# A change to a kernel

A Trainium2 kernel in raw Bass. Each change is traced through the code before it is run; then its result is given, and at the end why.

## The inputs

From the reference program:

~~~python
kernel_name = 'mk_xattn_ffn_d1_seqx_r8_02c0a2'
~~~

The reference program's inputs, by name, type and shape:

~~~text
x: float32 [4, 256, 128]
ctx_512: float32 [4, 64, 64]
L0_xattn_Wk: float32 [128, 128]
L0_xattn_bk: float32 [128]
L0_xattn_Wq: float32 [128, 128]
L0_xattn_bq: float32 [128]
L0_xattn_Wv: float32 [128, 128]
L0_xattn_bv: float32 [128]
L0_xattn_Wck: float32 [64, 128]
L0_xattn_bck: float32 [128]
L0_xattn_Wcq: float32 [128, 128]
L0_xattn_bcq: float32 [128]
L0_xattn_Wcv: float32 [64, 128]
L0_xattn_bcv: float32 [128]
L0_xattn_Wp: float32 [128, 128]
L0_xattn_bp: float32 [128]
L0_ffn_Wr: float32 [128, 32]
L0_ffn_br: float32 [32]
L0_ffn_Wg_s: float32 [128, 64]
L0_ffn_bg_s: float32 [64]
L0_ffn_Wu_s: float32 [128, 64]
L0_ffn_bu_s: float32 [64]
L0_ffn_Wd_s: float32 [64, 128]
L0_ffn_bd_s: float32 [128]
L0_ffn_Wg: float32 [32, 128, 64]
L0_ffn_bg: float32 [32, 64]
L0_ffn_Wu: float32 [32, 128, 64]
L0_ffn_bu: float32 [32, 64]
L0_ffn_Wd: float32 [32, 64, 128]
L0_ffn_bd: float32 [32, 128]
~~~

## The kernel

This version passes the check below. Parts that the changes do not touch are left out, as marked.

~~~python
from contextlib import ExitStack
import concourse.bass as bass
from concourse import mybir
F32 = mybir.dt.float32
F32R = mybir.dt.float32r
BF16 = mybir.dt.bfloat16
ACT = mybir.ActivationFunctionType
ALU = mybir.AluOpType
AX = mybir.AxisListType
P = 128
BATCH, SEQ, C = 4, 256, 128
CTX, CTX_C = 64, 64
HEADS, D = 16, 8
GROUP = 4
GROUPS = HEADS // GROUP
STEPS = BATCH * GROUPS
TOKENS = BATCH * SEQ
CTX_KEYS = BATCH * CTX
TILES = TOKENS // P
CHUNK = 512
CHUNKS = TOKENS // CHUNK
# ... lines 22 to 28 left out
EXPERTS, TOP, INNER = 32, 8, 64
SPREADS = 4
SPREAD_UNITS = 4
PAIRS = EXPERTS // 2
UNITS = PAIRS + 1
SHARED = PAIRS
# ... lines 35 to 40 stand in the diff
ORDER = ((1, BIAS_K), (0, BIAS_Q), (2, BIAS_CQ))
LEAD = 6
LAST = 4
WORK = ([(u, c) for c in range(CHUNKS) for u in range(LEAD)]
        + [(u, c) for u in range(LEAD, UNITS - LAST) for c in range(CHUNKS)]
        + [(u, c) for c in range(CHUNKS) for u in range(UNITS - LAST, UNITS)])
ITEMS = len(WORK)
assert WORK[-1][0] == SHARED
SLOTS = 6
ROUND_STEP = STEPS - SLOTS
LAST_USE = {u: max(n for n, e in enumerate(WORK) if e[0] == u) for u in range(UNITS)}
FIRST_USE = {u: min(n for n, e in enumerate(WORK) if e[0] == u) for u in range(UNITS)}
SPLIT_AT = {LAST_USE[u - SLOTS] + 4: u for u in range(SLOTS, UNITS)}
CHUNK_DONE = [max(n for n, e in enumerate(WORK) if e[1] == c) for c in range(CHUNKS)]
assert all(n < FIRST_USE[u] for n, u in SPLIT_AT.items()) and len(SPLIT_AT) == UNITS - SLOTS
B_NAT0, B_NATC, B_NAT1, B_ST, B_OUT, B_MISC = 0, 1, 2, 4, 6, 7
B_MAX = B_NAT1 + 1
B_GATE, B_UP, B_WIDE = 0, 2, 4
B_QKC, B_VALUE, B_BIAS, B_CK = 4, 7, 2, 3
B_CV = B_OUT
FIRST_BATCHES = 2
def build(nc, x, ctx, w, out):
    with ExitStack() as stack:
        def sb(name, shape, dt=F32, until=None):
            return (until or stack).enter_context(nc.sbuf_tensor(name, shape, dt))
        def sem(name):
            return stack.enter_context(nc.semaphore(name))
        psum = stack.enter_context(nc.psum_tensor("psum", [P, 8, CHUNK], F32))
# ... lines 69 to 72 left out
        fill = sb("fill", [P, CHUNK], BF16)
        minus_half = sb("minus_half", [P, TILES])
        head_mask = sb("head_mask", [P, GROUP])
        spread = sb("spread", [P, PAIRS, P], F32R)
# ... lines 77 to 96 left out
        stats = sb("stats", [P, TILES, 6])
# ... lines 98 to 101 left out
        x1 = sb("x1", [P, TILES, C])
        xT_hi = sb("xT_hi", [P, TOKENS], F32R)
        xT_lo = sb("xT_lo", [P, TOKENS], F32R)
        ctxT = sb("ctxT", [CTX_C, BATCH, 2, CTX])
        value = sb("value", [P, TILES, HEADS, D + 1])
        cvalue = sb("cvalue", [P, BATCH, HEADS // 2, 32 + D + 1])
        row_max = sb("row_max", [P, 2, 4, GROUP], F32R)
        probs = sb("probs", [P, 2, 4, CHUNK])
        o_sb = sb("o_sb", [P, 2, CHUNK])
        r_den = sb("r_den", [P, 16])
        o_norm = sb("o_norm", [P, 2, 4 * PART])
        y_nat = sb("y_nat", [P, 2, 2, C])
        yT_hi = sb("yT_hi", [P, SEQ], F32R)
        yT_lo = sb("yT_lo", [P, SEQ], F32R)
        x2_norm = sb("x2_norm", [P, 2, C])
# ... lines 117 to 122 stand in the diff
        r_top = sb("r_top", [P, 2])
        route = sb("route", [P, 2, 2, P])
        routeT = sb("routeT", [P, TOKENS], F32R)
        with ExitStack() as attention:
            queries = sb("queries", [P, 2, BATCH, 2, SEQ], F32R, until=attention)
# ... lines 128 to 132 left out
            ckey_blocks = sb("ckey_blocks", [P, GROUPS, BATCH, GROUP, CTX], F32R, until=attention)
            ckey_rows = sb("ckey_rows", [P, GROUPS, CTX_KEYS], F32R, until=attention)
            spread_f = sb("spread_f", [P, SPREAD_UNITS, P], until=attention)
        gate = sb("gate", [P, 3, CHUNK])
        gated = sb("gated", [P, 3, CHUNK])
        hid = sb("hid", [P, 3, CHUNK])
# ... lines 139 to 156 left out
        in_ffn = [sem(f"in_ffn{k}") for k in range(SLOTS)]
# ... lines 158 to 179 left out
        v_chain = sem("v_chain")
# ... lines 181 to 196 left out
        fill_set = sem("fill_set")
        have_neg_mean = sem("have_neg_mean")
        max_done = sem("max_done")
        normalized = sem("normalized")
# ... lines 201 to 203 left out
        x2_normed = sem("x2_normed")
        x2T_split = sem("x2T_split")
# ... lines 206 to 211 stand in the diff
        hid_lo_done = sem("hid_lo_done")
        last_hid = sem("last_hid")
# ... lines 214 to 225 left out
        exp_done = sem("exp_done")
        o_copied = sem("o_copied")
# ... lines 228 to 233 stand in the diff
        last_hi = sem("last_hi")
        ffnT_copied = sem("ffnT_copied")
# ... lines 236 to 255 left out
        m_wide = sem("m_wide")
# ... lines 257 to 262 left out
        def bank(n, cols=CHUNK):
            return psum[:, n, 0:cols]
# ... lines 265 to 267 left out
        TAIL = ("y_turn", "project", "x2_turn", "router")
        tail_at = {0: [("x_pair", FIRST_BATCHES)]}
        for b in range(FIRST_BATCHES, BATCH):
            tail_at[2 * b - 3] = [("keys_queries", b)]
# ... lines 272 to 301 stand in the diff
        def projected(b, n, half):
            if n == 0:
                return keys[:, half, tokens(b)]
            return queries[:, half, b, n - 1, :]
        def product_bank(b, n):
            if b < FIRST_BATCHES:
                return bank(B_QKC + n, SEQ)
            half = n % 2
            return psum[:, B_MISC, SEQ * half:SEQ * (half + 1)]
# ... lines 311 to 316 stand in the diff
            return hid_lo_done, VECTOR_LO.index(n) + 1
        def routed(n):
            return sum(u != SHARED for u, _ in WORK[:n])
        def rows_of(n):
            return slice(INNER if WORK[n][0] == SHARED else 0, P)
        HALF = CHUNK // 2
        HALVES = (slice(0, HALF), slice(HALF, CHUNK))
# ... lines 324 to 368 left out
        def load_unit(sp, u):
            slot = u % SLOTS
            if u >= SLOTS:
                sp.wait_ge(ffn_lo, u - SLOTS + 1)
            if u == SHARED:
                sp.dma_start(w_ffn[:, slot, 0, 0:INNER], w["Wg_s"]).then_inc(in_ffn[slot], 16)
                sp.dma_start(w_ffn[:, slot, 0, INNER:P], w["Wu_s"]).then_inc(in_ffn[slot], 16)
                sp.dma_start(w_ffn[INNER:P, slot, 2, :], w["Wd_s"]).then_inc(in_ffn[slot], 16)
                return
            for n, name in enumerate(("Wg", "Wu")):
                sp.dma_start(w_ffn[:, slot, n, :].rearrange("h (e i) -> h e i", e=2),
                             w[name][2 * u:2 * u + 2].rearrange("e h i -> h e i")).then_inc(in_ffn[slot], 16)
            sp.dma_start(w_ffn[:, slot, 2, :],
                         w["Wd"][2 * u:2 * u + 2].rearrange("e i h -> (e i) h")).then_inc(in_ffn[slot], 16)
        @block.sync
        def _(sp):
# ... lines 385 to 397 left out
            for n, name in enumerate(("bv", "bcv")):
                sp.dma_start(b_wide[:, n, :], row(w[name]).to_broadcast([P, C])).then_inc(in_wide, 16)
# ... lines 400 to 418 left out
            sp.dma_start(b_down[0:EXPERTS, :], w["bd"]).then_inc(in_down_bias, 16)
            sp.dma_start(b_down[EXPERTS:2 * EXPERTS, :], w["bd"]).then_inc(in_down_bias, 16)
            sp.dma_start(b_down[2 * EXPERTS:2 * EXPERTS + 1, :], row(w["bd_s"])).then_inc(in_down_bias, 16)
            sp.dma_start(b_wide[:, 2, :], row(w["bp"]).to_broadcast([P, C])).then_inc(in_bp, 16)
            sp.dma_start(b_r[:, :], row(w["br"]).to_broadcast([P, EXPERTS])).then_inc(in_router, 16)
# ... lines 424 to 434 left out
        def _(pool):
            chained = [0]
            def chain(ins):
                chained[0] += 1
                ins.then_inc(g_chain, 1)
                pool.wait_ge(g_chain, chained[0])
# ... lines 441 to 478 left out
            def expand_ctx(g):
                pool.wait_ge(placed_ck[g], 48)
                for j in range(GROUP):
                    blocks, rows, mine = ckey_block(g, j)
                    pool.tensor_tensor(blocks, rows, mine.unsqueeze(2).to_broadcast([ROWS, BATCH, CTX]),
                                       ALU.mult).then_inc(pool_ckey_blocks_set, 1)
# ... lines 485 to 488 left out
            def add_bp(b):
                for t in (2 * b, 2 * b + 1):
                    ins = pool.tensor_tensor(x_sb[:, t, :], x_sb[:, t, :], b_wide[:, 2, :], ALU.add)
# ... lines 492 to 505 left out
            def split_unit(u):
                k = u % SLOTS
                pool.wait_ge(ffn_rounded, u + 1)
                ins = pool.tensor_tensor(w_ffn_lo[:, k, :, :], w_ffn[:, k, :, :], w_ffn_hi[:, k, :, :].bitcast(F32),
                                         ALU.subtract).then_inc(ffn_lo, 1)
            def add_y(i):
                b, g = divmod(i, GROUPS)
                pool.wait_ge(normalized, i + 1)
                if g == 0 and b >= 2:
                    pool.wait_ge(t_y, b - 1)
                pool.tensor_tensor(y_nat[:, b % 2, :, PART * g:PART * (g + 1)],
                                   o_norm[:, i % 2, 0:2 * PART].rearrange("p (t c) -> p t c", t=2),
                                   o_norm[:, i % 2, 2 * PART:4 * PART].rearrange("p (t c) -> p t c", t=2),
                                   ALU.add).then_inc(y_added, 1)
            def tail(name, b):
                if name == "project":
                    pool.wait_ge(var2_ready, b + 1)
                    pool.tensor_tensor(rstd[:, 2 * b:2 * b + 2], var_eps[:, 2 * b:2 * b + 2], minus_half[:, 0:2],
                                       ALU.pow).then_inc(have_rstd, 1)
                    pool.wait_ge(x2_normed, 2 * b + 2)
            for i in range(STEPS):
# ... lines 527 to 536 left out
                for name, b in tail_at.get(i, ()):
                    tail(name, b)
                if i == 0:
# ... lines 540 to 542 left out
                    chain(pool.memset(route[:, :, :, :], 0.0))
                    pool.memset(route[:, :, :, 2 * EXPERTS:2 * EXPERTS + 1], 1.0).then_inc(zeroed, 1)
# ... lines 545 to 548 left out
                    add_bp(i // 2 - 1)
                if i < BATCH:
# ... lines 551 to 560 stand in the diff
                    pool.wait_ge(m_down, n - 2)
# ... lines 562 to 568 stand in the diff
                split_unit(u)
            lower_half(POOL_LO[-1])
        @block.scalar
        def _(act):
# ... lines 573 to 594 left out
            act.copy(ctxT[:, :, 1, :], psum[0:CTX_C, B_VALUE, 0:CTX_KEYS]
                     .rearrange("p (b k) -> p b k", b=BATCH)).then_inc(have_ctxT2, 1)
# ... lines 597 to 627 left out
            def shift(i):
                b, g = divmod(i, GROUPS)
                act.wait_ge(t_max, i + 1)
                act.copy(query_rows[SHIFT_ROW:ROWS, b % 2, g, :, :],
                         psum[0:GROUP, B_MAX, :].rearrange("p (s n) -> p s n", s=2)).then_inc(shift_placed, 1)
            def exps(i, parts):
                if i >= 2:
                    act.wait_ge(m_out, i - 1)
                for c in parts:
                    act.wait_ge(m_st, 4 * i + c + 1)
                    act.activation(probs[:, i % 2, c, :], bank(B_ST + c % 2), ACT.Exp,
                                   scale=SCALE).then_inc(exp_done, 1)
            def copy_out(i):
                act.wait_ge(m_out, i + 1)
                if i >= 2:
                    act.wait_ge(t_out, i - 1)
                act.copy(o_sb[:, i % 2, :], bank(B_OUT)).then_inc(o_copied, 1)
            def round_unit(u):
                k = u % SLOTS
                act.wait_ge(in_ffn[k], 48 * (u // SLOTS + 1))
                if u >= SLOTS:
                    act.wait_ge(m_down, LAST_USE[u - SLOTS] + 1)
                act.copy(w_ffn_hi[:, k, :, :], w_ffn[:, k, :, :]).then_inc(ffn_rounded, 1)
            def tail(name, b):
                if name == "x_pair":
                    act.wait_ge(t_x, b + 1)
                    copy_hi(xT_hi[:, CHUNK:TOKENS], bank(B_MISC), xT_rounded)
                if name == "keys_queries":
                    round_qkc(b, 0)
                    round_qkc(b, 1)
                if name == "cross_values":
                    act.wait_ge(m_v, b + 1)
                    round_qkc(b, 2)
                if name == "y_turn":
                    act.wait_ge(t_y, b + 1)
                    copy_hi(yT_hi[:, :], bank(B_MISC, SEQ), yT_rounded)
                if name == "x2_turn":
                    act.wait_ge(t_x2, b + 1)
                    copy_hi(xT_hi[:, tokens(b)], bank(B_MISC, SEQ), x2T_rounded)
                if name == "route_turn":
                    act.wait_ge(t_route, b + 1)
                    act.copy(routeT[:, tokens(b)], bank(B_MISC, SEQ)).then_inc(routeT_ready, 1)
            def tail_rest(name, b):
                if name == "router":
                    act.wait_ge(logits_ready, b + 1)
                    act.activation(exp_neg[:, :, :], logits[:, :, :], ACT.Exp, scale=-1.0).then_inc(exp_neg_ready, 1)
            def norm(t):
                act.activation(x1[:, t, :], x_sb[:, t, :], ACT.Identity, scale=rstd[:, t:t + 1],
                               bias=neg_mean[:, t:t + 1]).then_inc(x_normed, 1)
# ... lines 677 to 683 stand in the diff
                    for t in range(*NORM_GROUPS[2]):
                        norm(t)
                if i + 1 < STEPS:
                    shift(i + 1)
                exps(i, (1,))
                if i + 3 < STEPS:
# ... lines 690 to 697 left out
                if ROUND_STEP <= i < ROUND_STEP + SLOTS:
                    round_unit(i - ROUND_STEP)
                if i % 2 and 0 <= i // 2 - 3 < SPREADS:
                    k = i // 2 - 3
                    act.wait_ge(have_spread, k + 1)
                    act.copy(spread[:, SPREAD_UNITS * k:SPREAD_UNITS * (k + 1), :],
                             spread_f[:, :, :]).then_inc(spread_copied, 1)
                exps(i, (2, 3))
                for name, b in tail_at.get(i, ()):
                    tail(name, b)
                if i:
                    copy_out(i - 1)
                for name, b in tail_at.get(i, ()):
                    tail_rest(name, b)
# ... lines 712 to 724 stand in the diff
                    act.wait_ge(*keys_of(BATCH - 2 + k, g))
                    act.wait_ge(placed_q[k][g], 96)
            for g in range(GROUPS):
# ... lines 728 to 737 stand in the diff
                        else:
                            act.wait_ge(gated_done, routed(n - 2))
                    of = slice(0, INNER if u == SHARED else P)
# ... lines 741 to 746 stand in the diff
                    if n >= 4:
                        act.wait_ge(m_down, n - 3)
                    act.copy(hid_hi[rows_of(n - 1), (n - 1) % 3, :],
                             hid[rows_of(n - 1), (n - 1) % 3, :]).then_inc(hid_rounded, 1)
                left_over(n, "B")
                left_over(n, "C")
                if n in SPLIT_AT:
                    round_unit(SPLIT_AT[n])
                if n == CHUNK_DONE[0] + 3:
                    act.wait_ge(m_down, CHUNK_DONE[0] + 1)
                    act.copy(ffnT[:, :], bank(6)).then_inc(ffnT_copied, 1)
# ... lines 758 to 765 left out
            for part in HALVES:
                act.copy(ffnT[:, part], bank(7)[:, part]).then_inc(ffnT_copied, 1)
        @block.vector
        def _(dve):
            chained = [0]
            def chain(ins):
                chained[0] += 1
                ins.then_inc(v_chain, 1)
                dve.wait_ge(v_chain, chained[0])
            def norm_stats(src, tiles, done):
# ... lines 776 to 781 left out
                dve.tensor_scalar(var_eps[:, tiles], moments[:, tiles, 1], LN_EPS, None, ALU.add).then_inc(done, 1)
# ... lines 783 to 787 left out
            def norm(k):
                dve.wait_ge(have_rstd, k + 1)
                for t in range(*NORM_GROUPS[k]):
                    dve.tensor_scalar(x1[:, t, :], x_sb[:, t, :], moments[:, t, 0:1], rstd[:, t:t + 1],
                                      ALU.subtract, ALU.mult).then_inc(x_normed, 1)
            def expand(i):
# ... lines 794 to 797 left out
                for j in (0, 1):
                    blocks, rows, mine = key_block(i, j)
                    dve.tensor_scalar(blocks, rows, mine, None, ALU.mult).then_inc(v_blocks_set, 1)
            def expand_ctx(g):
                dve.wait_ge(placed_ck[g], 48)
                for j in (0, 1):
                    blocks, rows, mine = ckey_block(g, j)
                    dve.tensor_scalar(blocks, rows, mine, None, ALU.mult).then_inc(v_ckey_blocks_set, 1)
# ... lines 806 to 808 left out
            dve.memset(fill[:, :], 0.0).then_inc(fill_set, 1)
# ... lines 810 to 814 left out
            dve.tensor_tensor(head_mask[:, :], head_mask[:, :], ident[:, SHIFT_ROW:ROWS], ALU.add).then_inc(have_mask, 1)
# ... lines 816 to 822 left out
            def value_add(dst, src, which, done):
                dve.tensor_tensor(dst, src, which, ALU.add).then_inc(done, 1)
# ... lines 825 to 827 left out
            def split_qkc(b, n):
                bias = ORDER[n][1]
                dve.wait_ge(qkc_rounded, 3 * b + max(n, b >= FIRST_BATCHES) + 1)
                dve.scalar_tensor_tensor(out=projected(b, n, 1), in0=product_bank(b, n),
                                         scalar=bias_cols[:, bias:bias + 1],
                                         in1=projected(b, n, 0).bitcast(F32),
                                         op0=ALU.add, op1=ALU.subtract).then_inc(qkc_split, 1)
# ... lines 835 to 846 left out
            dve.tensor_copy(bias_cols[:, BIAS_Q:BIAS_ROWS],
                            bank(B_BIAS, 4)).then_inc(have_bias_cols, 1)
# ... lines 849 to 852 left out
            dve.scalar_tensor_tensor(out=ckeys[:, 1, :], in0=bank(B_CK, CTX_KEYS),
                                     scalar=bias_cols[:, BIAS_CK:BIAS_CK + 1], in1=ckeys[:, 0, :].bitcast(F32),
                                     op0=ALU.add, op1=ALU.subtract).then_inc(ck_split, 1)
# ... lines 856 to 873 left out
            def maxima(i, outputs=-1):
                to = row_max[:, i % 2, :, :]
# ... lines 876 to 888 left out
                for name, b in between_at.get(i - 2, ()):
                    long_part(name, b)
# ... lines 891 to 901 left out
                if outputs >= 0:
                    normalize(outputs)
# ... lines 904 to 910 stand in the diff
                    dve.wait_ge(y_added, i - 1)
                dve.tensor_tensor(o_norm[:, i % 2, :].rearrange("p (j d) -> p j d", d=D), turned[:, :, 0:D],
                                  r_den[:, :].unsqueeze(2).to_broadcast([P, 16, D]), ALU.mult)\
                   .then_inc(normalized, 1)
            def tail(name, b):
                mine = slice(2 * b, 2 * b + 2)
                if name == "x_pair":
                    dve.wait_ge(xT_rounded, b + 1)
                    lo_half(xT_lo[:, CHUNK:TOKENS], bank(B_MISC), xT_hi[:, CHUNK:TOKENS], xT_split)
                if name == "keys_queries":
                    split_qkc(b, 0)
                    split_qkc(b, 1)
                if name == "cross_values":
                    split_qkc(b, 2)
                    values(b)
                if name == "y_turn":
                    dve.wait_ge(yT_rounded, b + 1)
                    lo_half(yT_lo[:, :], bank(B_MISC, SEQ), yT_hi[:, :], yT_split)
                if name == "project":
                    dve.wait_ge(m_proj, b + 1)
                    dve.wait_ge(have_x_bp, b + 1)
                    dve.tensor_tensor(x1[:, mine, :], bank(B_MISC, SEQ).rearrange("p (t c) -> p t c", t=2),
                                      x_sb[:, mine, :], ALU.add).then_inc(x1_ready, 1)
                if name == "x2_turn":
                    dve.wait_ge(x2T_rounded, b + 1)
                    lo_half(xT_lo[:, tokens(b)], bank(B_MISC, SEQ), xT_hi[:, tokens(b)],
                            x2T_split)
                if name == "router":
                    dve.wait_ge(m_router, b + 1)
                    dve.tensor_tensor(logits[:, :, :], bank(B_MISC, 2 * EXPERTS).rearrange("p (t e) -> p t e", t=2),
                                      b_r[:, :].unsqueeze(1).to_broadcast([P, 2, EXPERTS]),
                                      ALU.add).then_inc(logits_ready, 1)
            def tail_rest(name, b):
                mine = slice(2 * b, 2 * b + 2)
# ... lines 945 to 959 stand in the diff
                    dve.wait_ge(have_rstd, len(NORM_GROUPS) + b + 1)
                    for t in range(2):
# ... lines 962 to 967 stand in the diff
                                             in1=affinity[:, :, :], op0=ALU.is_lt, op1=ALU.mult)
                    chain(dve.tensor_scalar(top_sum[:, :], top_sum[:, :], 1e-9, None, ALU.add))
                    chain(dve.reciprocal(r_top[:, :], top_sum[:, :]))
                    chain(dve.tensor_tensor(affinity[:, :, :], affinity[:, :, :],
                                            r_top[:, :].unsqueeze(2).to_broadcast([P, 2, EXPERTS]), ALU.mult))
                    if b >= 2:
                        dve.wait_ge(t_route, b - 1)
                    if b == 0:
                        dve.wait_ge(zeroed, 4)
                    to = route[:, b % 2, :, :]
                    chain(dve.tensor_copy(to[:, :, 0:EXPERTS].bitcast(F32R), affinity[:, :, :]))
                    dve.tensor_tensor(to[:, :, EXPERTS:2 * EXPERTS], affinity[:, :, :], to[:, :, 0:EXPERTS],
                                      ALU.subtract).then_inc(route_ready, 1)
            dve.wait_ge(t_ffn_bias, 1)
            dve.tensor_copy(bias_cols[:, 0:2 * UNITS],
                            psum[:, B_BIAS, GROUP:GROUP + 2 * UNITS]).then_inc(have_ffn_bias, 1)
# ... lines 984 to 991 left out
            dve.scalar_tensor_tensor(out=neg_mean[:, rest], in0=moments[:, rest, 0], scalar=-1.0, in1=rstd[:, rest],
                                     op0=ALU.mult, op1=ALU.mult).then_inc(have_neg_mean, 1)
# ... lines 994 to 998 left out
            for i in range(STEPS):
                if i + 3 < STEPS:
                    expand(i + 3)
# ... lines 1002 to 1014 stand in the diff
                    tail(name, b)
# ... lines 1016 to 1022 left out
            def residual(c, part, turned, done):
                first = (CHUNK * c + part.start) // P
                tiles = slice(first, first + (part.stop - part.start) // P)
                dve.wait_ge(t_ffn, done)
# ... lines 1027 to 1043 stand in the diff
                k, rows = n % 3, rows_of(n)
# ... lines 1045 to 1052 stand in the diff
                    dve.wait_ge(gate_done, n + 1)
# ... lines 1054 to 1061 stand in the diff
                    dve.wait_ge(hid_rounded, n - 2)
                    dve.wait_ge(*lo_done(n - 3))
                if u != SHARED:
                    dve.wait_ge(m_wide, routed(n + 1))
                    dve.wait_ge(gated_done, routed(n + 1))
                    dve.tensor_tensor(hid[:, n % 3, :], gated[:, n % 3, :], bank(B_WIDE + n % 2),
                                      ALU.mult).then_inc(hid_done, 1)
                else:
                    for h, part in enumerate((slice(0, CHUNK),) if n < LAST_ITEM else HALVES):
                        dve.wait_ge(gate_done, n + 1 + h)
                        dve.scalar_tensor_tensor(out=hid[INNER:P, n % 3, part],
                                                 in0=psum[INNER:P, B_GATE + n % 2, part],
                                                 scalar=bias_cols[INNER:P, BIAS_UP + u:BIAS_UP + u + 1],
                                                 in1=gate[INNER:P, n % 3, part], op0=ALU.add, op1=ALU.mult
                                                 ).then_inc(hid_done if n < LAST_ITEM else last_hid, 1)
                left_over(n, "C")
# ... lines 1078 to 1094 left out
        def _(pe):
            misc_read = []
            def take_misc(reader, count):
                if misc_read:
                    pe.wait_ge(*misc_read.pop())
                if reader:
                    misc_read.append((reader, count))
# ... lines 1102 to 1112 left out
            def project(b):
# ... lines 1114 to 1140 left out
            pe.wait_ge(fill_set, 1)
# ... lines 1142 to 1156 left out
            pe.transpose(bank(B_BIAS, 4), qkc_bias[:, :], ident[0:4, 0:4]).then_inc(t_bias, 1)
# ... lines 1158 to 1171 left out
            def natural(i, output=-1):
# ... lines 1173 to 1191 left out
                def tile_1():
# ... lines 1193 to 1195 left out
                    masked(bank(B_MAX), 1, 1).then_inc(m_nat, 1)
                masked(bank(B_NAT0), 0, 0).then_inc(m_nat, 1)
# ... lines 1198 to 1227 left out
            def scores(i, c):
# ... lines 1229 to 1233 left out
                to = B_ST + c % 2
# ... lines 1235 to 1249 left out
            def attend_self(i):
                b, g = divmod(i, GROUPS)
                if i:
                    pe.wait_ge(o_copied, i)
                else:
                    pe.wait_ge(have_cvalue, 2)
                pe.wait_ge(have_value, b + 1)
                pe.wait_ge(selected, 2 * i + 1)
                for j in range(GROUP):
                    pe.matmul(psum[32 * j:32 * j + D + 1, B_OUT, 0:SEQ], value[:, 2 * b, GROUP * g + j, :],
                              probs[:, i % 2, j // 2, SEQ * (j % 2):SEQ * (j % 2 + 1)], start=True, stop=False,
                              skip_group_check=True)
                pe.wait_ge(selected, 2 * i + 2)
                for j in range(GROUP):
                    pe.matmul(psum[32 * j:32 * j + D + 1, B_OUT, P:SEQ], value[:, 2 * b + 1, GROUP * g + j, :],
                              probs[:, i % 2, 2, P * j:P * (j + 1)], start=False, stop=True, skip_group_check=True)
            def attend_context(i):
                b, g = divmod(i, GROUPS)
                pe.wait_ge(exp_done, 4 * i + 4)
                for j in range(2):
                    ins = pe.matmul(psum[64 * j:64 * j + 32 + D + 1, B_OUT, SEQ:2 * SEQ],
                                    cvalue[:, b, 2 * g + j, :], probs[:, i % 2, 3, SEQ * j:SEQ * (j + 1)],
                                    start=False, stop=True, skip_group_check=True)
# ... lines 1273 to 1281 stand in the diff
                reader = {"x_pair": xT_split, "keys_queries": qkc_split, "cross_values": have_value, "y_turn": yT_split, "project": x1_ready,
                          "x2_turn": x2T_split, "router": logits_ready,
                          "route_turn": routeT_ready}[name]
                take_misc(reader, 3 * b + 2 if name == "keys_queries" else b + 1)
                if name == "x_pair":
                    pe.wait_ge(x_normed, TILES)
                    for k in range(2 * b, TILES):
                        ins = pe.transpose(psum[:, B_MISC, P * (k % 4):P * (k % 4 + 1)], x1[:, k, :], ident[:, :])
# ... lines 1290 to 1328 left out
            project(1)
            turn_max(0)
            natural(1)
            for i in range(STEPS):
# ... lines 1333 to 1338 left out
                if i + 1 < STEPS:
                    turn_max(i + 1)
                if i + 2 < STEPS:
                    natural(i + 2, i - 2)
                    scores(i, 2)
# ... lines 1344 to 1349 stand in the diff
                for name, b in tail_at.get(i, ()):
# ... lines 1351 to 1369 stand in the diff
                cols = slice(c * CHUNK, (c + 1) * CHUNK)
# ... lines 1371 to 1373 left out
                if n >= 2:
                    pe.wait_ge(gate_done, n - 1)
                    if WORK[n - 2][0] == SHARED:
# ... lines 1377 to 1382 stand in the diff
                    u, c = WORK[n]
                    k = u % SLOTS
                    cols = slice(c * CHUNK, (c + 1) * CHUNK)
                    if n < LAST_ITEM:
                        project_gate(n)
                    left_over(n, "A")
                    if u != SHARED:
                        if n >= 2:
                            pe.wait_ge(gated_done, routed(n - 1))
# ... lines 1392 to 1404 stand in the diff
                    m = n - 2
                    u, c = WORK[m]
                    k = u % SLOTS
                    cols = slice(c * CHUNK, (c + 1) * CHUNK)
                    y = bank(6 + c)
                    rows = rows_of(m)
# ... lines 1411 to 1416 stand in the diff
                        pe.wait_ge(*lo_done(m))
                        product3(y, w_ffn_hi[rows, k, 2, :], w_ffn_lo[rows, k, 2, :], hid_hi[rows, m % 3, :],
                                 hid_lo[rows, m % 3, :], start=False, stop=u == UNITS - 1).then_inc(m_down, 1)
                    else:
                        for h, part in enumerate(HALVES):
                            pe.wait_ge(last_lo, h + 1)
# ... lines 1423 to 1428 stand in the diff
            for h, part in enumerate(HALVES):
                turn_ffn(pe, part, bank(h), 2 + h)
# ... lines 1431 to 1451 left out
~~~

## The check

Each version is built for the chip and then run in the instruction-level simulator with its race detector on. The run must end, and the outputs must be finite and agree with the reference within bounds. A version can fail by a data race, a semaphore race, a deadlock, NaN or inf, wrong values, a read of memory that it has not written, or a refusal by the build. The simulator fills memory that was never written with NaN and refuses most reads of bytes that still belong to an earlier tile.

## Change 1, to the kernel above

~~~diff
--- before.py
+++ after.py
@@ -35,6 +35,7 @@
 SCALE = float(1.0 / D ** 0.5)
 LN_EPS = 1e-5
 MASKED = -1e30
+TINY = 1.37e-30
 BIAS_GATE, BIAS_UP = 0, UNITS
 BIAS_Q, BIAS_K, BIAS_CQ, BIAS_CK = range(2 * UNITS, 2 * UNITS + 4)
 BIAS_ROWS = 2 * UNITS + 4
@@ -117,6 +118,8 @@
         logits = sb("logits", [P, 2, EXPERTS])
         exp_neg = sb("exp_neg", [P, 2, EXPERTS])
         affinity = sb("affinity", [P, 2, EXPERTS])
+        r_logits = sb("r_logits", [P, 2, EXPERTS])
+        silu_table = sb("silu_table", [P, 1])
         top = sb("top", [P, 2, TOP])
         not_top = sb("not_top", [P, 2, EXPERTS])
         top_sum = sb("top_sum", [P, 2])
@@ -206,6 +209,7 @@
         w_r_split = sem("w_r_split")
         b_down_split = sem("b_down_split")
         logits_ready = sem("logits_ready")
+        logits_guarded = sem("logits_guarded")
         route_ready = sem("route_ready")
         gated_done = sem("gated_done")
         hid_done = sem("hid_done")
@@ -228,6 +232,7 @@
         yT_rounded = sem("yT_rounded")
         x2T_rounded = sem("x2T_rounded")
         exp_neg_ready = sem("exp_neg_ready")
+        silu_ready = sem("silu_ready")
         routeT_ready = sem("routeT_ready")
         gate_done = sem("gate_done")
         hid_rounded = sem("hid_rounded")
@@ -272,30 +277,41 @@
             tail_at[2 * b - 2] = [("cross_values", b)]
         late_at = {}
         between_at = {}
-        for b in range(BATCH - 1):
+        for b in range(BATCH - 2):
             for n, name in enumerate(TAIL):
                 tail_at.setdefault(4 * b + 6 + n, []).append((name, b))
             between_at[4 * b + 8] = [("norm", b)]
-            late_at[4 * b + 11] = [("route_turn", b)]
-        beside = {(0, "A"): ("attend", STEPS - 1),
-                  (0, "B"): ("turn_out", STEPS - 2),
-                  (1, "A"): ("x2_turn", BATCH - 2),
-                  (1, "B"): ("router", BATCH - 2),
-                  (1, "C"): ("turn_out", STEPS - 1),
-                  (2, "A"): ("y_turn", BATCH - 1),
-                  (2, "B"): ("project", BATCH - 1),
-                  (3, "A"): ("route_turn", BATCH - 2),
-                  (4, "A"): ("x2_turn", BATCH - 1),
-                  (4, "B"): ("router", BATCH - 1),
-                  (6, "A"): ("route_turn", BATCH - 1)}
-        v_beside = {(0, "B"): ("norm", BATCH - 2),
-                    (1, "C"): ("router", BATCH - 2),
-                    (2, "A"): ("weights", BATCH - 2),
-                    (2, "C"): ("project", BATCH - 1),
-                    (3, "B"): ("norm", BATCH - 1),
-                    (4, "C"): ("router", BATCH - 1),
-                    (5, "A"): ("weights", BATCH - 1)}
-        assert max(beside) <= (LEAD, "A")
+        late_at[11] = [("route_turn", 0)]
+        late_at[STEPS - 3] = [("y_turn", 2)]
+        tail_at[STEPS - 2] = [("project", 2)]
+        between_at[STEPS - 1] = [("norm", 2)]
+        tail_at[STEPS - 1] = [("x2_turn", 2), ("route_turn", 1)]
+        pe_beside = {(0, "A"): [("attend", STEPS - 1), ("turn_out", STEPS - 2), ("router", 2)],
+                     (0, "B"): [("turn_out", STEPS - 1)],
+                     (1, "B"): [("y_turn", 3)],
+                     (2, "C"): [("project", 3)],
+                     (3, "C"): [("route_turn", 2)],
+                     (4, "A"): [("x2_turn", 3)],
+                     (4, "C"): [("router", 3)],
+                     (LEAD, "B"): [("route_turn", 3)]}
+        act_beside = {(0, "B"): [("router", 2)],
+                      (1, "B"): [("y_turn", 3)],
+                      (4, "A"): [("x2_turn", 3)],
+                      (3, "C"): [("route_turn", 2)],
+                      (5, "A"): [("router", 3)],
+                      (LEAD, "A"): [("route_turn", 3)]}
+        v_beside = {(0, "A"): [("turn_out", STEPS - 2), ("router", 2)],
+                    (0, "B"): [("turn_out", STEPS - 1)],
+                    (1, "B"): [("top", 2)],
+                    (2, "A"): [("y_turn", 3)],
+                    (2, "B"): [("weights", 2)],
+                    (3, "A"): [("project", 3), ("stats", 3)],
+                    (3, "B"): [("norm", 3)],
+                    (4, "A"): [("x2_turn", 3)],
+                    (5, "A"): [("router", 3)],
+                    (5, "B"): [("top", 3)],
+                    (5, "C"): [("weights", 3)]}
+        RSTD_ITEM = 2
         LAST_ITEM = ITEMS - 1
         POOL_LO = [*range(8), LAST_ITEM - 2]
         VECTOR_LO = [n for n in range(LAST_ITEM) if n not in POOL_LO]
@@ -311,6 +327,8 @@
         def value_bank(b):
             half = b >= FIRST_BATCHES
             return psum[:, B_VALUE, SEQ * half:SEQ * (half + 1)]
+        def turned_bank(i):
+            return {STEPS - 2: B_ST + 1, STEPS - 1: B_OUT}.get(i, B_MISC)
         def lo_done(n):
             if n in POOL_LO:
                 return pool_lo_done, POOL_LO.index(n) + 1
@@ -551,10 +569,11 @@
                     pass
                 elif i % 2 and i // 2 - 2 < SPREADS:
                     make_spread(i // 2 - 2)
-                if ROUND_STEP <= i < ROUND_STEP + SLOTS:
+                if ROUND_STEP <= i < STEPS - 1:
                     split_unit(i - ROUND_STEP)
             add_y(STEPS - 2)
             add_y(STEPS - 1)
+            split_unit(SLOTS - 1)
             def lower_half(n):
                 pool.wait_ge(hid_rounded, n + 1)
                 if n >= 3:
@@ -562,7 +581,7 @@
                 pool.tensor_tensor(hid_lo[:, n % 3, :], hid[:, n % 3, :], hid_hi[:, n % 3, :].bitcast(F32),
                                    ALU.subtract).then_inc(pool_lo_done, 1)
             for n in POOL_LO[:-1]:
-                if ("project", BATCH - 1) in [beside.get((n, slot)) for slot in "ABC"]:
+                if n == RSTD_ITEM:
                     tail("project", BATCH - 1)
                 lower_half(n)
             for u in range(SLOTS, UNITS):
@@ -677,7 +696,7 @@
             shift(0)
             expand_ctx(1)
             expand(2)
-            for i in range(STEPS):
+            for i in range(STEPS - 2):
                 exps(i, (0,))
                 if i == 0:
                     act.wait_ge(have_neg_mean, 1)
@@ -712,13 +731,26 @@
                 for name, b in late_at.get(i, ()):
                     tail(name, b)
             def left_over(n, slot):
-                name, b = beside.get((n, slot), ("", 0))
-                if name == "attend":
-                    copy_out(b)
-                tail(name, b)
-                name, b = v_beside.get((n, slot), ("", 0))
-                if name == "router":
-                    tail_rest(name, b)
+                for name, b in act_beside.get((n, slot), ()):
+                    if name == "router":
+                        act.wait_ge(logits_guarded, b - 1)
+                        act.activation(exp_neg[:, :, :], logits[:, :, :], ACT.Silu).then_inc(silu_ready, 1)
+                    else:
+                        tail(name, b)
+            i = STEPS - 2
+            exps(i, (0,))
+            shift(i + 1)
+            exps(i, (1,))
+            copy_out(i - 1)
+            exps(i, (2, 3))
+            i = STEPS - 1
+            exps(i, (0, 1))
+            round_unit(SLOTS - 2)
+            copy_out(i - 1)
+            exps(i, (2, 3))
+            for name, b in tail_at[i]:
+                if name == "x2_turn":
+                    tail(name, b)
             act.wait_ge(have_ffn_bias, 1)
             for k in range(2):
                 for g in range(GROUPS):
@@ -728,10 +760,15 @@
                 act.wait_ge(placed_ck[g], 48)
             for g in range(1, GROUPS):
                 act.wait_ge(pool_placed_k[g], 48)
+            act.wait_ge(fill_set, 1)
+            act.activation(silu_table[:, :], fill[:, 0:1], ACT.Silu)
+            copy_out(i)
             for n in range(ITEMS + 1):
                 if n < ITEMS:
                     u, _ = WORK[n]
                     act.wait_ge(m_gate, n + 1)
+                    if n == 1:
+                        round_unit(SLOTS - 1)
                     if n >= 3:
                         if WORK[n - 3][0] == SHARED:
                             act.wait_ge(hid_done, n - 2)
@@ -741,6 +778,8 @@
                     for part in (slice(0, CHUNK),) if n < LAST_ITEM else HALVES:
                         act.activation(gate[rows_of(n), n % 3, part], psum[of, B_GATE + n % 2, part], ACT.Silu,
                                        bias=bias_cols[of, BIAS_GATE + u:BIAS_GATE + u + 1]).then_inc(gate_done, 1)
+                if n == 0:
+                    tail("route_turn", 1)
                 left_over(n, "A")
                 if 1 <= n <= LAST_ITEM:
                     act.wait_ge(hid_done, n)
@@ -904,7 +943,7 @@
                 dve.wait_ge(m_nat, 3 * i + 3)
                 tile_1()
             def normalize(i):
-                turned = bank(B_MISC).rearrange("p (j d) -> p j d", d=32)
+                turned = bank(turned_bank(i)).rearrange("p (j d) -> p j d", d=32)
                 dve.wait_ge(t_out, i + 1)
                 chain(dve.reciprocal(r_den[:, :].unsqueeze(2), turned[:, :, D:D + 1]))
                 if i >= 2:
@@ -945,15 +984,22 @@
                 if name == "project":
                     dve.wait_ge(x1_ready, b + 1)
                     norm_stats(x1, mine, var2_ready)
-                if name == "router":
+                if name == "router" and b >= 2:
+                    dve.wait_ge(logits_ready, b + 1)
+                    dve.tensor_scalar(logits[:, :, :], logits[:, :, :], TINY, None, ALU.add).then_inc(logits_guarded, 1)
+                    dve.wait_ge(logits_guarded, b - 1)
+                    chain(dve.reciprocal(r_logits[:, :, :], logits[:, :, :]))
+                if name == "router" and b < 2:
                     dve.wait_ge(exp_neg_ready, b + 1)
                     chain(dve.tensor_scalar(exp_neg[:, :, :], exp_neg[:, :, :], 1.0, None, ALU.add))
                     chain(dve.reciprocal(affinity[:, :, :], exp_neg[:, :, :]))
-                    for t in range(2):
-                        ins = dve.max(top[:, t, :], affinity[:, t, :])
-                    chain(ins)
-                    for t in range(2):
-                        dve.match_replace(not_top[:, t, :], top[:, t, :], affinity[:, t, :], -1.0)
+                    best_of()
+            def best_of():
+                for t in range(2):
+                    ins = dve.max(top[:, t, :], affinity[:, t, :])
+                chain(ins)
+                for t in range(2):
+                    dve.match_replace(not_top[:, t, :], top[:, t, :], affinity[:, t, :], -1.0)
             def long_part(name, b):
                 mine = slice(2 * b, 2 * b + 2)
                 if name == "norm":
@@ -962,6 +1008,10 @@
                         k = 2 * b + t
                         dve.tensor_scalar(x2_norm[:, t, :], x1[:, k, :], moments[:, k, 0:1], rstd[:, k:k + 1],
                                           ALU.subtract, ALU.mult).then_inc(x2_normed, 1)
+                if name == "top":
+                    dve.wait_ge(silu_ready, b - 1)
+                    chain(dve.tensor_tensor(affinity[:, :, :], exp_neg[:, :, :], r_logits[:, :, :], ALU.mult))
+                    best_of()
                 if name == "weights":
                     chain(dve.tensor_reduce(top_sum[:, :], top[:, :, :], AX.X, ALU.add))
                     dve.scalar_tensor_tensor(out=affinity[:, :, :], in0=not_top[:, :, :], scalar=0.0,
@@ -1002,13 +1052,15 @@
                 if i + 2 < STEPS:
                     maxima(i + 2, i - 2)
                 else:
-                    normalize(i - 2)
+                    if i == STEPS - 2:
+                        long_part("weights", 1)
                     for name, b in between_at.get(i, ()):
                         long_part(name, b)
+                    normalize(i - 2)
                 for name, b in tail_at.get(i, ()):
                     tail(name, b)
-                if ("router", (i - 10) // 4) in tail_at.get(i - 1, ()):
-                    long_part("weights", (i - 10) // 4)
+                if ("router", 0) in tail_at.get(i - 1, ()):
+                    long_part("weights", 0)
                 for name, b in tail_at.get(i, ()):
                     tail_rest(name, b)
                 for name, b in late_at.get(i, ()):
@@ -1027,17 +1079,17 @@
                 dve.tensor_tensor(result[:, tiles, :], turned.rearrange("p (t h) -> p t h", h=C),
                                   x1[:, tiles, :], ALU.add).then_inc(result_ready, 1)
             def left_over(n, slot):
-                name, b = v_beside.get((n, slot), ("", 0))
-                if name == "norm":
-                    long_part(name, b)
-                name, b = beside.get((n, slot), ("", 0))
-                if name == "turn_out":
-                    normalize(b)
-                tail(name, b)
-                name, b = v_beside.get((n, slot), ("", 0))
-                if name == "weights":
-                    long_part(name, b)
-                tail_rest(name, b)
+                for name, b in v_beside.get((n, slot), ()):
+                    if name == "turn_out":
+                        normalize(b)
+                    elif name == "stats":
+                        tail_rest("project", b)
+                    elif name in ("top", "weights", "norm"):
+                        long_part(name, b)
+                    else:
+                        tail(name, b)
+                        if name == "router":
+                            tail_rest(name, b)
             def lower_half(n):
                 dve.wait_ge(hid_rounded, n + 1)
                 dve.wait_ge(m_down, n - 2)
@@ -1045,8 +1097,6 @@
                 lo_half(hid_lo[rows, k, :], hid[rows, k, :], hid_hi[rows, k, :], hid_lo_done)
             for n in range(ITEMS):
                 left_over(n, "A")
-                if n == 0:
-                    left_over(n, "B")
                 u, _ = WORK[n]
                 if u != SHARED:
                     dve.wait_ge(m_up, routed(n + 1))
@@ -1054,8 +1104,7 @@
                     dve.scalar_tensor_tensor(out=gated[:, n % 3, :], in0=bank(B_UP + n % 2),
                                              scalar=bias_cols[:, BIAS_UP + u:BIAS_UP + u + 1],
                                              in1=gate[:, n % 3, :], op0=ALU.add, op1=ALU.mult).then_inc(gated_done, 1)
-                if n:
-                    left_over(n, "B")
+                left_over(n, "B")
                 if n - 1 in VECTOR_LO and n < LAST_ITEM:
                     lower_half(n - 1)
                 if n >= 3:
@@ -1273,9 +1322,11 @@
                 ins.then_inc(m_out, 1)
             def turn_out(i):
                 pe.wait_ge(o_copied, i + 1)
-                take_misc(normalized, i + 1)
+                to = turned_bank(i)
+                if to == B_MISC:
+                    take_misc(normalized, i + 1)
                 for n in range(4):
-                    ins = pe.transpose(psum[:, B_MISC, P * n:P * (n + 1)], o_sb[:, i % 2, P * n:P * (n + 1)],
+                    ins = pe.transpose(psum[:, to, P * n:P * (n + 1)], o_sb[:, i % 2, P * n:P * (n + 1)],
                                        ident[:, :])
                 ins.then_inc(t_out, 1)
             def tail(name, b):
@@ -1344,6 +1395,7 @@
                     scores(i, 3)
                 else:
                     attend_self(i - 1)
+                    attend_context(i - 1)
                     turn_out(i - 2)
                     scores(i, 2)
                     scores(i, 3)
@@ -1351,19 +1403,18 @@
                     tail(name, b)
                 if i and i + 2 < STEPS:
                     attend_self(i - 1)
-                if i:
                     attend_context(i - 1)
                 for name, b in late_at.get(i, ()):
                     tail(name, b)
             def left_over(n, slot):
-                name, b = beside.get((n, slot), ("", 0))
-                if name == "attend":
-                    attend_self(b)
-                    attend_context(b)
-                elif name == "turn_out":
-                    turn_out(b)
-                elif name:
-                    tail(name, b)
+                for name, b in pe_beside.get((n, slot), ()):
+                    if name == "attend":
+                        attend_self(b)
+                        attend_context(b)
+                    elif name == "turn_out":
+                        turn_out(b)
+                    else:
+                        tail(name, b)
             def project_gate(n):
                 u, c = WORK[n]
                 k = u % SLOTS
@@ -1377,6 +1428,16 @@
                         pe.wait_ge(hid_done, n - 1)
                 product3(bank(B_GATE + n % 2), w_ffn_hi[:, k, 0, :], w_ffn_lo[:, k, 0, :], xT_hi[:, cols],
                          xT_lo[:, cols]).then_inc(m_gate, 1)
+            def spread_routes(n):
+                u, c = WORK[n]
+                if u == 0:
+                    pe.wait_ge(routeT_ready, 2 * c + 2)
+                if n == 1:
+                    pe.wait_ge(normalized, STEPS - 1)
+                if n >= 2:
+                    pe.wait_ge(hid_done, n - 1)
+                pe.matmul(bank(B_WIDE + n % 2), spread[:, u, :], routeT[:, c * CHUNK:(c + 1) * CHUNK], start=True,
+                          stop=True).then_inc(m_wide, 1)
             pe.wait_ge(b_down_split, 1)
             for n in range(ITEMS + 2):
                 if n < ITEMS:
@@ -1392,13 +1453,8 @@
                         product3(bank(B_UP + n % 2), w_ffn_hi[:, k, 1, :], w_ffn_lo[:, k, 1, :], xT_hi[:, cols],
                                  xT_lo[:, cols]).then_inc(m_up, 1)
                     left_over(n, "B")
-                    if u == 0:
-                        pe.wait_ge(routeT_ready, 2 * c + 2)
-                    if u != SHARED:
-                        if n >= 2:
-                            pe.wait_ge(hid_done, n - 1)
-                        pe.matmul(bank(B_WIDE + n % 2), spread[:, u, :], routeT[:, cols], start=True,
-                                  stop=True).then_inc(m_wide, 1)
+                    if u != SHARED and n != LEAD:
+                        spread_routes(n)
                 if n == LAST_ITEM - 1:
                     project_gate(LAST_ITEM)
                 if n >= 2:
@@ -1411,6 +1467,8 @@
                     if u == 0:
                         if c:
                             take_misc(None, 0)
+                        else:
+                            pe.wait_ge(normalized, STEPS)
                         pe.matmul(y, b_down_hi[:, :], routeT[:, cols], start=True, stop=False, skip_group_check=True)
                         pe.matmul(y, b_down_lo[:, :], routeT[:, cols], start=False, stop=False, skip_group_check=True)
                     if m < LAST_ITEM:
@@ -1423,6 +1481,8 @@
                             ins = product3(y[:, part], w_ffn_hi[rows, k, 2, :], w_ffn_lo[rows, k, 2, :],
                                            hid_hi[rows, m % 3, part], hid_lo[rows, m % 3, part], start=False)
                         ins.then_inc(m_down, 1)
+                if n == LEAD:
+                    spread_routes(n)
                 left_over(n, "C")
                 if n == CHUNK_DONE[0] + 4:
                     turn_ffn(pe, slice(0, CHUNK), bank(6), 1)
~~~

### Trace

1. Hunks in order.
- `TINY`, SBUF `r_logits` (256 B per partition), `silu_table` (4 B), and semaphores `logits_guarded` and `silu_ready`.
- Tables: `TAIL` is regular for b=0,1 only. b=2 goes to steps 13 to 15, b=3 to per-engine item tables.
- `turned_bank`: step 14 uses bank 5, step 15 uses bank 6.
- Pool: units 0..4 split in the loop, unit 5 after `add_y(15)`; `RSTD_ITEM`=2.
- ACT: loop stops at 13, steps 14 and 15 written out, `round_unit(4)`/`(5)` moved, Silu replaces Exp for b>=2.
- DVE: `normalize` bank, new router and `top`, weights 1 moved, left-over dispatch.
- PE: `turn_out` bank, `attend_context` placement, `spread_routes`, wait on `normalized` before bank 6.

2. Unit rounding. The ACT loop covers i=10..13, so units 0..3. Then `round_unit(SLOTS - 2)` is 4 and `round_unit(SLOTS - 1)` at n=1 is 5, in order, so `ffn_rounded` reaches 6. Pool splits 0..4 at i=10..14, then 5. Does Pool's step 14 wait for unit 4 lock up? ACT reaches it after `exps(15,(0,1))`, which needs `m_out` 14 and scores 15. `m_out` 14 comes from `attend_context(13)`, now ahead of `turn_out(12)` in PE step 14. Nothing printed there needs Pool past `split_unit(4)`. The Pool lines that open a step (527-536) are left out.

3. ACT step 14 does `copy_out(13)` before `exps(14,(2,3))`. PE issues `attend_self(13)`, `attend_context(13)`, `turn_out(12)`, then `scores(14,2)`. `copy_out(13)` needs `m_out` 14 and `t_out` 12, both met ahead of those scores. At step 15 `copy_out(14)` needs `m_out` 15 and `t_out` 13; PE gives the first before `scores(15,2)`. No cycle.

4. b=2 tail. Late step 13 `y_turn` needs `y_added` 12, hence `normalized` 12, which `maxima(15, 11)` supplies in DVE step 13. PE's `natural(15, 11)` feeds it. Step 14 `project` then follows `yT_split` 3. Pool step 14 waits `var2_ready` 3, raises `have_rstd` to 6, and waits `x2_normed` 6. DVE step 15 runs `norm` 2 before `normalize(13)`, so it needs no later Pool increment: its `have_rstd` threshold is 3+2+1=6. Had `normalize(13)` come first, it would ask only `y_added` 12. The sequence runs.

5. `x2_norm` is single-buffered. Norm 2 overwrites what `x2_turn` 1 read; DVE passed `x2T_rounded` 2 in step 12, which follows those transposes. Norm 3 at (3,B) likewise follows DVE's step 15 `x2_turn`.

6. Bank 5 for `turn_out(14)`. Who else reads it? The exps of score chunk 3 do; `attend_context(15)` first waits `exp_done` 64 on the same queue. The next writer is `spread_routes(1)`, with `pe.wait_ge(normalized, STEPS - 1)` = 15. Bank 4 for item 0 is also free by `exp_done` 64.

7. Bank 6 for `turn_out(15)`. It waits `o_copied` 16, so ACT has read the attention output. DVE reads the turned data, and the first y write at m=0 has `pe.wait_ge(normalized, STEPS)`. That bias matmul has start=True, so old has_written bits are cleared as the Trainium skill's PSUM page states. Both users are fenced.

8. Bank 7 chain: `turn_out(13)` -> `x2_turn` 2 -> `route_turn` 1 -> `router` 2 -> `y_turn` 3 -> `project` 3 -> `route_turn` 2 -> `x2_turn` 3 -> `router` 3 -> `route_turn` 3 -> y of chunk 1. Each passes `take_misc`; the two off-bank turns skip it. Thresholds are `normalized` 14, `x2T_split` 3, `routeT_ready` 2, `logits_ready` 3, and so on, b+1 each time.

9. Start of items. PE does `project_gate(0)` before slot A, attends step 15, and ACT's `copy_out(15)` precedes its wait on `m_gate` 1. PE `router` 2 needs `routeT_ready` 2; ACT gives it by `if n == 0: tail("route_turn", 1)` after only `m_gate` 1. Could ACT (0,B) block everything? It waits `logits_guarded` 1 = b-1, raised by DVE (0,A) after `m_router` 3 and `normalize(14)`. `t_out` 15 is issued before the router matmul. It resolves.

10. Pool next: `add_y(15)` needs `normalized` 16 from DVE (0,B), which needs `t_out` 16, `y_added` 14 and the item 0 gate. Then `split_unit(5)` needs ACT n=1, reached after `m_gate` 2. PE (1,B) `y_turn` needs `y_added` 16, which comes before `split_unit(5)`. Good.

11. Item 2: PE (2,C) `project` 3 needs `yT_split` 4 from DVE (2,A), after ACT (1,B). Pool before `lower_half(2)` waits `var2_ready` 4 from DVE (3,A), then `x2_normed` 8 from DVE (3,B). DVE up to there needs no `lo_done(2)`: item 3 hid asks `lo_done(0)`. PE down m=1 at n=3 needs `lo_done(1)`, which Pool finished. PE (4,A) `x2_turn` 3 needs `x2_normed` 8 and `routeT_ready` 3, the latter from ACT (3,C) after PE (3,C).

12. Items 5 and 6. ACT (5,A) waits `logits_guarded` 2 from DVE (5,A), fed by PE (4,C). DVE (5,C) raises `route_ready` to 4 after hid 5, whose `m_wide` 6 PE issued at n=5. PE (6,B) turns the route; ACT (6,A) awaits `t_route` 4 after `m_gate` 7, already issued. Down m=4 needs `hid_rounded` 5, done at ACT n=5. `spread_routes(6)` follows with `routeT_ready` 4 and `hid_done` 5. The order of `m_wide` increments stays 1, 2, ..., so DVE thresholds hold.

13. Routing data. DVE adds TINY in place, waits its own `logits_guarded`, then takes the reciprocal under `chain`; ACT only reads `logits`. `silu_ready` b-1 is 1 and 2. `exp_neg` is rewritten for b=3 after `logits_guarded` 2, behind top 2's chained read. `logits` b=3 follows DVE's `silu_ready` 1 wait. Is silu(x)/x the sigmoid? Yes, and x=0 gives about 0.5 through TINY. Extra rounding is near fp32 level in the simulator unless its Silu is coarse; `best_of` matches exact stored values.

14. `match_replace` has no increment, yet `not_top` is read after the chained `tensor_reduce` behind it. VectorE is a strict FIFO, but the Trainium skill warns that the DRAIN after every DVE op alone does not make read-after-write safe; one intervening operation and its semaphore wait stand between here. Weights 1 at step 14 follow router 1's step 13, with `y_turn` in between. `route[:, 0]` for b=2 waits `t_route` 1; b=3 waits 2.

15. `silu_table` write: input `fill[:, 0:1]` was memset and `fill_set` is waited; an activation from bf16 SBUF to fp32 SBUF is legal. Nobody reads the result. The 260 added bytes are small, and the totals of space and semaphores cannot be formed.

16. Buffers `o_sb` and `o_norm`: `copy_out(15)` waits `t_out` 14, `normalize(15)` waits `y_added` 14, each matching parity. `yT_hi` for b=3 is written after `t_y` 4, behind `project(2)` on PE.

17. No fault is found on printed lines. The riskiest new access is `turn_out(15)` into bank 6, closed by `o_copied` 16 before it and `pe.wait_ge(normalized, STEPS)` after. The remaining risk lies in the left-out Pool and PE step openings and in selection precision near ties. The forecast is a pass.

Verdict before the run: it passes the check (chance of passing: 82 in 100).

### Result

The version passed the check.

## Why change 1 passed

A near version failed with a data race:

~~~text
RaceCondition: Single-core race (core 0)
READ(r_logits) without proper synchronization with prior op WRITE(r_logits) which is DVE instruction #273, but this READ is only synchronized with DVE instructions through #272.
Prior Instruction I-1810 : DVE Reciprocal wait:S[logits_guarded]>=2 out=[dt.float32@r_logits_set:[[64, 128], [1, 64]]] in=[dt.float32@logits_set:[[64, 128], [1, 64]]] 
Current Instruction I-1815 : DVE TensorTensor wait:S[silu_ready]>=2 out=[dt.float32@affinity_set:[[64, 128], [1, 64]]] in=[dt.float32@exp_neg_set:[[64, 128], [1, 64]], dt.float32@r_logits_set:[[64, 128], [1, 64]]] op=AluOpType.mult  update:S[v_chain]++1
~~~

From that version to this one:

~~~diff
--- before.py
+++ after.py
@@ -989,5 +989,5 @@
                     dve.tensor_scalar(logits[:, :, :], logits[:, :, :], TINY, None, ALU.add).then_inc(logits_guarded, 1)
                     dve.wait_ge(logits_guarded, b - 1)
-                    dve.reciprocal(r_logits[:, :, :], logits[:, :, :])
+                    chain(dve.reciprocal(r_logits[:, :, :], logits[:, :, :]))
                 if name == "router" and b < 2:
                     dve.wait_ge(exp_neg_ready, b + 1)
~~~

The place where the near version of this change broke is the hand-over of `r_logits` inside VectorE. `tail_rest("router", b)` writes it for b>=2, and `long_part("top", b)` reads it in the multiply with `exp_neg`. Between them stands `dve.wait_ge(silu_ready, b - 1)`, but ACT raises `silu_ready` after waiting only for `logits_guarded`, which the TINY addition increments before the reciprocal. So that wait proves nothing about the reciprocal.

In the passing version `chain(dve.reciprocal(r_logits[:, :, :], logits[:, :, :]))` gives the reciprocal its own `v_chain` increment and makes VectorE wait for it. The near version had the bare `dve.reciprocal(...)`. Its message names exactly that pair: the Reciprocal waiting on `logits_guarded`>=2 (I-1810) and the TensorTensor waiting on `silu_ready`>=2 (I-1815), synchronised only through DVE #272 while the write is #273. The value 2 is b=3.

The rule comes from the message: a same-engine read needs synchronisation with the write. The VectorE page of the Trainium skill agrees that the DRAIN alone does not make such a read safe. It also says one intervening DVE op removes the stale read it measured; whether the near version would go stale on a chip is not run.

The trace in hindsight. The forecast was right. Step 13 decided it: it names the `chain` on the reciprocal, though in half a line and without noting that `silu_ready` does not cover that write; step 17 ranked bank 6 as riskiest instead. Step 9 holds: DVE (0,A) waits `m_router` 3 in `tail("router", 2)` before the TINY addition raises `logits_guarded`. Step 1 is incomplete where it sends b=2 to steps 13 to 15: its `router`, `top`, `weights` and `route_turn` stand in the item tables, as steps 8 and 9 use them in part. The pass settles the doubts on Silu rounding and on the left-out Pool and PE step openings, for the simulator. Step 2 and step 17 named those left-out lines.

To carry over. When an engine's result is later read on the same engine behind another engine's semaphore alone, with no wait of its own on the write, check that this semaphore's chain starts at an increment on the write itself or on a later compute instruction or drain of that engine, and not at an earlier instruction such as the one that prepared its input.
